# A change to a kernel

A Trainium2 kernel in raw Bass. Each change is traced through the code before it is run; then its result is given, and at the end why.

## The inputs

The reference program's inputs, by name, type and shape:

~~~text
dense_ctx: float32 [2048, 16]
ids: int32 [2048, 27]
tbl_0: float32 [1250, 128]
tbl_1: float32 [1000, 128]
tbl_2: float32 [1250, 128]
tbl_3: float32 [1250, 128]
tbl_4: float32 [1250, 128]
tbl_5: float32 [1250, 128]
tbl_6: float32 [125000, 128]
tbl_7: float32 [12500, 128]
tbl_8: float32 [1000, 128]
tbl_9: float32 [1250, 128]
tbl_10: float32 [12500, 128]
tbl_11: float32 [1250, 128]
tbl_12: float32 [1000, 128]
tbl_13: float32 [1250, 128]
tbl_14: float32 [12500, 128]
tbl_15: float32 [12500, 128]
tbl_16: float32 [12500, 128]
tbl_17: float32 [1000, 128]
tbl_18: float32 [1000, 128]
tbl_19: float32 [1250, 128]
tbl_20: float32 [1000, 128]
tbl_21: float32 [1250, 128]
tbl_22: float32 [1000, 128]
tbl_23: float32 [1250, 128]
tbl_24: float32 [1000, 128]
tbl_25: float32 [1250, 128]
tbl_26: float32 [1250, 128]
W_top1: float32 [367, 512]
b_top1: float32 [512]
W_top2: float32 [512, 256]
b_top2: float32 [256]
W_top3: float32 [256, 1]
~~~

## The kernel

This version passes the check below.

~~~python
from contextlib import ExitStack
import numpy as np
import concourse.bass as bass
from concourse import mybir
P = 128
FEATURES = 27
DIM = 128
BATCH = 2048
CTX = 16
HID1, HID2 = 512, 256
TILES = BATCH // P
GROUP = 2
GROUPS = TILES // GROUP
WIDE = GROUP * P
QUAD = 32
QUADS = P // QUAD
SLOT = 7
UNIT_SETS = 8
UNIT = UNIT_SETS * QUADS
UNITS = WIDE // UNIT
SMALL_ROWS = 1000
CHUNKS = 8
ROWS_P = SMALL_ROWS // CHUNKS
SMALL = 8
LARGE = FEATURES - SMALL
TURNS = (LARGE + 3) // 4
GROUP_TURNS = SMALL // 2 + GROUP * TURNS
PER_BANK = GROUP_TURNS // 2
CTX_AT = P - QUAD
def turn_slots(k):
    return min(4, LARGE - 4 * k)
def small_turn(k):
    return k // 2 if k < SMALL // 2 else k // 2 + TURNS
def tile_turn(s, k):
    return SMALL // 4 + k if s == 0 else SMALL // 2 + TURNS + k
def tower(nc, ids, ids_small, large_tables, small_tables, ctx_t, w1_upper, w1_lower, b1, w2, b2, w3, out):
    fp32, fp32r, int32 = mybir.dt.float32, mybir.dt.float32r, mybir.dt.int32
    ACT = mybir.ActivationFunctionType
    ALU = mybir.AluOpType
    with ExitStack() as stack:
        def sb(name, shape, dt=fp32):
            return stack.enter_context(nc.sbuf_tensor(name, shape, dt))
        def sem(name):
            return stack.enter_context(nc.semaphore(name))
        ids_sb = sb("ids_sb", [P, TILES * LARGE], int32)
        ids_now = sb("ids_now", [P, GROUP, LARGE], int32)
        rows = sb("rows", [P, GROUP, LARGE, DIM])
        side = sb("side", [P, BATCH])
        ids_row = sb("ids_row", [SMALL, WIDE], fp32r)
        picks = sb("picks", [SMALL, SMALL, P], fp32r)
        row_no = sb("row_no", [P, CHUNKS])
        raw = sb("raw", [P, 2, CHUNKS * DIM])
        low_h = sb("low_h", [P, HID1], fp32r)
        low_raw = sb("low_raw", [P, HID1])
        row_int = sb("row_int", [P, CHUNKS], int32)
        table_h = sb("table_h", [P, SMALL, CHUNKS, DIM], fp32r)
        table_l = sb("table_l", [P, SMALL, CHUNKS, DIM], fp32r)
        onehot = sb("onehot", [P, 2, CHUNKS, WIDE], fp32r)
        emb = sb("emb", [P, WIDE, QUAD])
        inter_h = sb("inter_h", [P, SLOT, WIDE], fp32r)
        inter_l = sb("inter_l", [P, SLOT, WIDE], fp32r)
        hid1 = sb("hid1", [P, HID1 // P, WIDE])
        hid2 = sb("hid2", [P, HID2 // P, WIDE])
        w1_sb = sb("w1_sb", [P, SLOT, HID1], fp32r)
        w2_sb = sb("w2_sb", [P, HID1 // P, HID2])
        w3_sb = sb("w3_sb", [P, HID2 // P])
        b1_sb = sb("b1_sb", [P, HID1 // P])
        b2_sb = sb("b2_sb", [P, HID2 // P])
        ident = sb("ident", [P, P])
        y_sb = sb("y_sb", [P, TILES])
        ps_t = [stack.enter_context(nc.psum_tensor(f"ps_t{i}", [P, 4 * P], fp32)) for i in range(2)]
        ps_g = [stack.enter_context(nc.psum_tensor(f"ps_g{i}", [P, UNIT_SETS, P], fp32)) for i in range(2)]
        ps_h = stack.enter_context(nc.psum_tensor("ps_h", [P, 2, WIDE], fp32))
        ps_i = stack.enter_context(nc.psum_tensor("ps_i", [P, 2, WIDE], fp32))
        ids_in = sem("ids_in")
        ids_staged = sem("ids_staged")
        pool_passed = sem("pool_passed")
        ids_small_in = sem("ids_small_in")
        ctx_in = sem("ctx_in")
        weights_in = sem("weights_in")
        raw_in = [sem(f"raw_in_{i}") for i in range(2)]
        raw_high = sem("raw_high")
        raw_used = sem("raw_used")
        const_zero = sem("const_zero")
        const_made = sem("const_made")
        pads_zero = sem("pads_zero")
        picks_made = sem("picks_made")
        row_no_made = sem("row_no_made")
        low_made = sem("low_made")
        ids_row_ready = sem("ids_row_ready")
        ids_spread = sem("ids_spread")
        onehot_ready = [sem(f"onehot_ready_{i}") for i in range(2)]
        onehot_used = [sem(f"onehot_used_{i}") for i in range(2)]
        rows_in = [[sem(f"rows_in_{s}_{k}") for k in range(TURNS)] for s in range(GROUP)]
        transposed = sem("transposed")
        turn_out = [sem(f"turn_out_{i}") for i in range(2)]
        unit_done = sem("unit_done")
        unit_high = sem("unit_high")
        unit_low = sem("unit_low")
        layer1_done = sem("layer1_done")
        layer1_out = sem("layer1_out")
        layer2_done = sem("layer2_done")
        layer2_out = sem("layer2_out")
        layer3_done = sem("layer3_done")
        layer3_out = sem("layer3_out")
        out_stored = sem("out_stored")
        def block_aps(u, j, q, inter):
            n = min(SLOT, FEATURES - q * SLOT)
            to = inter[QUAD * q:QUAD * (q + 1), 0:n, u * UNIT:(u + 1) * UNIT]
            of = ps_g[u % 2][QUAD * j:QUAD * (j + 1), :, j * FEATURES + q * SLOT:j * FEATURES + q * SLOT + n]
            return to.rearrange("p m (c b) -> p b c m", b=QUADS)[:, j], of
        def raw_arrived(n):
            return sum(16 if m < SMALL else 32 for m in range(n % 2, n + 1, 2))
        block = stack.enter_context(nc.Block())
        @block.sync
        def _(sp):
            sp.dma_start(ids_sb[:, :], ids).then_inc(ids_in, 16)
            sp.dma_start(side[0:SMALL, :].bitcast(int32), ids_small).then_inc(ids_small_in, 16)
            for n in range(SMALL + SLOT):
                if n >= 2:
                    sp.wait_ge(raw_used, n - 1)
                if n < SMALL:
                    sp.dma_start(raw[0:ROWS_P, n % 2, :], small_tables[n].rearrange("(p c) d -> p (c d)", c=CHUNKS)
                                 ).then_inc(raw_in[n % 2], 16)
                else:
                    j = n - SMALL
                    sp.dma_start(raw[:, n % 2, 0:HID1], w1_upper[:, j, :]).then_inc(raw_in[n % 2], 16)
                    sp.dma_start(raw[:, n % 2, HID1:2 * HID1], w1_lower[:, j, :]).then_inc(raw_in[n % 2], 16)
                if n == 0:
                    for copy in range(2):
                        sp.dma_start(side[CTX_AT + copy * CTX:CTX_AT + (copy + 1) * CTX, :], ctx_t
                                     ).then_inc(ctx_in, 16)
            sp.dma_start(w2_sb[:, :, :], w2).then_inc(weights_in, 16)
            sp.dma_start(b1_sb[:, :], b1).then_inc(weights_in, 16)
            sp.dma_start(b2_sb[:, :], b2).then_inc(weights_in, 16)
            sp.dma_start(w3_sb[:, :], w3).then_inc(weights_in, 16)
            sp.wait_ge(layer3_out, GROUPS + 1)
            sp.dma_start(out, y_sb[:, :]).then_inc(out_stored, 16)
            sp.wait_ge(out_stored, 16)
        @block.gpsimd
        def _(pool):
            def gather_tile(indices, s):
                for i in range(LARGE):
                    nc.gpsimd.indirect_dma_start(
                        rows[:, s, i, :], None, large_tables[i],
                        bass.IndirectOffsetOnAxis(ap=indices[:, i:i + 1], axis=0),
                    ).then_inc(rows_in[s][i // 4], 16)
            nc.gpsimd.memset(ident[:, :], 0.0).then_inc(const_zero, 1)
            nc.gpsimd.memset(hid1[0:SMALL, :, :], 0.0).then_inc(const_zero, 1)
            pool.wait_ge(const_zero, 2)
            nc.gpsimd.affine_select(out=ident[:, :], in_=ident[:, :], compare_op=ALU.not_equal, fill=1.0,
                                    base=0, pattern=[[-1, P]], channel_multiplier=1).then_inc(const_made, 1)
            block_of = hid1[0:SMALL, :, :].rearrange("p c d -> p (c d)").rearrange("p (k d) -> p k d", k=SMALL)
            nc.gpsimd.affine_select(out=block_of, in_=block_of, compare_op=ALU.not_equal, fill=1.0,
                                    base=0, pattern=[[-1, SMALL], [0, P]], channel_multiplier=1).then_inc(const_made, 1)
            nc.gpsimd.iota(row_int[:, :], pattern=[[1, CHUNKS]], base=0,
                           channel_multiplier=CHUNKS).then_inc(const_made, 1)
            pool.wait_ge(ids_in, 16)
            for s in range(GROUP):
                gather_tile(ids_sb[:, s * LARGE:(s + 1) * LARGE], s)
            with pool.Fori(1, GROUPS) as g:
                for s in range(GROUP):
                    pool.wait_ge(transposed, (g - 1) * (GROUP * TURNS) + (s + 1) * TURNS)
                    pool.sem_inc(pool_passed, 1)
                    nc.gpsimd.tensor_copy(ids_now[:, s, :], ids_sb[:, bass.ds(g * (GROUP * LARGE) + s * LARGE, LARGE)]
                                          ).then_inc(ids_staged, 1)
                    pool.wait_ge(ids_staged, (g - 1) * GROUP + (s + 1))
                    pool.sem_inc(pool_passed, 1)
                    gather_tile(ids_now[:, s, :], s)
        @block.tensor
        def _(pe):
            def spread_ids(k, g):
                for i in range(2):
                    last = nc.tensor.matmul(ps_i[:, i, :], picks[:, k + i, :], ids_row[:, :], start=True, stop=True)
                last.then_inc(ids_spread, 1)
            def look_up_small(k, g):
                turn = small_turn(k)
                pe.wait_ge(onehot_ready[k % 2], g * (SMALL // 2) + (k // 2 + 1))
                if k % 2 == 1 and k + 1 < SMALL:
                    spread_ids(k + 1, g)
                if k % 2 == 0:
                    pe.wait_ge(turn_out[turn % 2], g * PER_BANK + (turn // 2 + 1))
                to = ps_t[turn % 2][:, (k % 2) * WIDE:(k % 2 + 1) * WIDE]
                for c in range(CHUNKS):
                    for part in (table_h, table_l):
                        last = nc.tensor.matmul(to, part[0:ROWS_P, k, c, :], onehot[0:ROWS_P, k % 2, c, :],
                                                start=(c == 0 and part is table_h),
                                                stop=(c == CHUNKS - 1 and part is table_l))
                last.then_inc(onehot_used[k % 2], 1)
            def transpose_tile(s, g):
                for k in range(TURNS):
                    turn = tile_turn(s, k)
                    pe.wait_ge(rows_in[s][k], (g + 1) * (16 * turn_slots(k)))
                    pe.wait_ge(turn_out[turn % 2], g * PER_BANK + (turn // 2 + 1))
                    for i in range(turn_slots(k)):
                        last = nc.tensor.transpose(ps_t[turn % 2][:, i * P:(i + 1) * P], rows[:, s, 4 * k + i, :],
                                                   ident[:, :])
                    last.then_inc(transposed, 1)
            def layer1(c, g):
                if c == 0:
                    pe.wait_ge(unit_low, (g + 1) * UNITS + 2)
                    pe.wait_ge(layer3_out, g + 1)
                else:
                    pe.wait_ge(layer1_out, g * (HID1 // P) + c)
                for part in (inter_h, inter_l):
                    for j in range(SLOT):
                        last = nc.tensor.matmul(ps_h[:, c % 2, :], w1_sb[:, j, c * P:(c + 1) * P], part[:, j, :],
                                                start=(j == 0 and part is inter_h),
                                                stop=(j == SLOT - 1 and part is inter_l))
                last.then_inc(layer1_done, 1)
            def layer2(c, g):
                if c == 0:
                    pe.wait_ge(layer1_out, (g + 1) * (HID1 // P))
                else:
                    pe.wait_ge(layer2_out, g * (HID2 // P) + c)
                for j in range(HID1 // P):
                    last = nc.tensor.matmul(ps_h[:, c, :], w2_sb[:, j, c * P:(c + 1) * P], hid1[:, j, :],
                                            start=(j == 0), stop=(j == HID1 // P - 1))
                last.then_inc(layer2_done, 1)
            def layer3(g):
                pe.wait_ge(layer2_out, (g + 1) * (HID2 // P))
                for s in range(GROUP):
                    for j in range(HID2 // P):
                        last = nc.tensor.matmul(ps_h[:, 0, s:s + 1], hid2[:, j, s * P:(s + 1) * P], w3_sb[:, j:j + 1],
                                                start=(j == 0), stop=(j == HID2 // P - 1))
                last.then_inc(layer3_done, 1)
            layers_behind = {0: lambda g: layer1(0, g), 1: lambda g: layer1(1, g), 2: lambda g: layer1(2, g),
                             3: lambda g: layer1(3, g), 5: lambda g: layer2(0, g), 6: lambda g: layer2(1, g),
                             7: layer3}
            def look_up(g, first):
                for k in range(SMALL):
                    if first:
                        pe.wait_ge(raw_used, k + 1)
                    look_up_small(k, g)
                    if not first and k in layers_behind:
                        layers_behind[k](g - 1)
                    if k == SMALL // 2 - 1:
                        transpose_tile(0, g)
                transpose_tile(1, g)
            def multiply(g, last_group):
                if not last_group:
                    pe.wait_ge(ids_row_ready, g + 2)
                    spread_ids(0, g + 1)
                for i in range(2):
                    pe.wait_ge(turn_out[i], (g + 1) * PER_BANK + 1)
                for u in range(UNITS):
                    pe.wait_ge(unit_low, g * UNITS + (u + 1))
                    for c in range(UNIT_SETS):
                        b = u * UNIT + c * QUADS
                        last = nc.tensor.matmul(
                            ps_g[u % 2][:, c, 0:QUADS * FEATURES].rearrange("p (b f) -> p b f", b=QUADS),
                            emb[:, b:b + QUADS, :].rearrange("p b f -> p (b f)"),
                            emb[:, b:b + QUADS, 0:FEATURES], start=True, stop=True)
                    last.then_inc(unit_done, 1)
            pe.wait_ge(const_made, 3)
            pe.wait_ge(picks_made, 1)
            pe.wait_ge(ids_row_ready, 1)
            spread_ids(0, 0)
            look_up(0, True)
            pe.wait_ge(pads_zero, 1)
            multiply(0, False)
            pe.wait_ge(raw_used, SMALL + SLOT)
            pe.wait_ge(weights_in, 16 * 4)
            with pe.Fori(1, GROUPS - 1) as g:
                look_up(g, False)
                multiply(g, False)
            look_up(GROUPS - 1, False)
            multiply(GROUPS - 1, True)
            for c in range(HID1 // P):
                layer1(c, GROUPS - 1)
            for c in range(HID2 // P):
                layer2(c, GROUPS - 1)
            layer3(GROUPS - 1)
        @block.scalar
        def _(act):
            def copy_small(k, g):
                turn = small_turn(k)
                act.wait_ge(onehot_used[1], g * (SMALL // 2) + (k // 2 + 2))
                nc.scalar.copy(emb[:, :, LARGE + k:LARGE + k + 2], ps_t[turn % 2][:, :].rearrange("p (f b) -> p b f", f=2)
                               ).then_inc(turn_out[turn % 2], 1)
            def copy_tile(s, g):
                for k in range(TURNS):
                    turn, n = tile_turn(s, k), turn_slots(k)
                    act.wait_ge(transposed, g * (GROUP * TURNS) + (s * TURNS + k + 1))
                    nc.scalar.copy(emb[:, s * P:(s + 1) * P, 4 * k:4 * k + n],
                                   ps_t[turn % 2][:, 0:n * P].rearrange("p (f b) -> p b f", f=n)
                                   ).then_inc(turn_out[turn % 2], 1)
            def layer1_act(c, g):
                act.wait_ge(layer1_done, g * (HID1 // P) + (c + 1))
                nc.scalar.activation(hid1[:, c, :], ps_h[:, c % 2, :], ACT.Relu, bias=b1_sb[:, c:c + 1]
                                     ).then_inc(layer1_out, 1)
            def layer2_act(c, g):
                act.wait_ge(layer2_done, g * (HID2 // P) + (c + 1))
                nc.scalar.activation(hid2[:, c, :], ps_h[:, c, :], ACT.Relu, bias=b2_sb[:, c:c + 1]
                                     ).then_inc(layer2_out, 1)
            def layer3_act(g):
                act.wait_ge(layer3_done, g + 1)
                nc.scalar.copy(y_sb[:, bass.ds(g * GROUP, GROUP)], ps_h[:, 0, 0:GROUP]).then_inc(layer3_out, 1)
            layers_behind = {0: lambda g: layer1_act(0, g), 1: lambda g: layer1_act(1, g),
                             2: lambda g: layer1_act(2, g), 3: lambda g: layer1_act(3, g),
                             5: lambda g: layer2_act(0, g), 6: lambda g: layer2_act(1, g), 7: layer3_act}
            def look_up(g, first):
                for k in range(SMALL):
                    if k % 2 == 1:
                        copy_small(k - 1, g)
                    if not first and k in layers_behind:
                        layers_behind[k](g - 1)
                    if k == SMALL // 2 - 1:
                        copy_tile(0, g)
                copy_tile(1, g)
            def high_parts(g):
                for u in range(UNITS):
                    act.wait_ge(unit_done, g * UNITS + (u + 1))
                    if u == 0:
                        nc.scalar.copy(inter_h[CTX_AT:P, SLOT - 1, :], side[CTX_AT:P, bass.ds(g * WIDE, WIDE)])
                    for j in range(QUADS):
                        for q in range(QUADS):
                            to, of = block_aps(u, j, q, inter_h)
                            last = nc.scalar.copy(to, of)
                        last.then_inc(unit_high, 1)
            act.sem_inc(turn_out[0], 1)
            act.sem_inc(turn_out[1], 1)
            act.sem_inc(layer3_out, 1)
            for n in range(SMALL + SLOT):
                act.wait_ge(raw_in[n % 2], raw_arrived(n))
                if n < SMALL:
                    nc.scalar.copy(table_h[0:ROWS_P, n, :, :].rearrange("p c d -> p (c d)"), raw[0:ROWS_P, n % 2, :]
                                   ).then_inc(raw_high, 1)
                else:
                    nc.scalar.copy(w1_sb[:, n - SMALL, :], raw[:, n % 2, 0:HID1])
                    act.wait_ge(raw_used, n)
                    nc.scalar.copy(low_h[:, :], raw[:, n % 2, HID1:2 * HID1]).then_inc(raw_high, 1)
            act.wait_ge(ctx_in, 32)
            act.wait_ge(weights_in, 16 * 4)
            look_up(0, True)
            high_parts(0)
            with act.Fori(1, GROUPS - 1) as g:
                look_up(g, False)
                high_parts(g)
            look_up(GROUPS - 1, False)
            high_parts(GROUPS - 1)
            for c in range(HID1 // P):
                layer1_act(c, GROUPS - 1)
            for c in range(HID2 // P):
                layer2_act(c, GROUPS - 1)
            layer3_act(GROUPS - 1)
        @block.vector
        def _(dve):
            def cast_ids(g):
                nc.vector.tensor_copy(ids_row[:, :], side[0:SMALL, bass.ds(g * WIDE, WIDE)].bitcast(int32)
                                      ).then_inc(ids_row_ready, 1)
            def compare(k, g):
                dve.wait_ge(ids_spread, g * (SMALL // 2) + (k // 2 + 1))
                dve.wait_ge(onehot_used[k % 2], g * (SMALL // 2) + (k // 2 + 1))
                nc.vector.tensor_tensor(
                    onehot[0:ROWS_P, k % 2, :, :],
                    ps_i[0:ROWS_P, k % 2, :].unsqueeze(1).to_broadcast([ROWS_P, CHUNKS, WIDE]),
                    row_no[0:ROWS_P, :].unsqueeze(2).to_broadcast([ROWS_P, CHUNKS, WIDE]),
                    ALU.is_equal).then_inc(onehot_ready[k % 2], 1)
            def split_table(n):
                dve.wait_ge(raw_high, n + 1)
                nc.vector.tensor_tensor(
                    table_l[0:ROWS_P, n, :, :].rearrange("p c d -> p (c d)"), raw[0:ROWS_P, n % 2, :],
                    table_h[0:ROWS_P, n, :, :].rearrange("p c d -> p (c d)").bitcast(fp32),
                    ALU.subtract).then_inc(raw_used, 1)
            def split_weights(j):
                n = SMALL + j
                dve.wait_ge(raw_high, n + 1)
                nc.vector.tensor_tensor(low_raw[:, :], raw[:, n % 2, HID1:2 * HID1], low_h[:, :].bitcast(fp32),
                                        ALU.subtract).then_inc(low_made, 1)
                dve.wait_ge(low_made, j + 1)
                nc.vector.tensor_tensor(w1_sb[:, j, :], w1_sb[:, j, :].bitcast(fp32), low_raw[:, :], ALU.add
                                        ).then_inc(raw_used, 1)
            def low_parts(g, last_group):
                for u in range(UNITS):
                    for j in range(QUADS):
                        dve.wait_ge(unit_high, g * (UNITS * QUADS) + (u * QUADS + j + 1))
                        if u == 0 and j == 0:
                            nc.vector.tensor_tensor(
                                inter_l[CTX_AT:P, SLOT - 1, :], side[CTX_AT:P, bass.ds(g * WIDE, WIDE)],
                                inter_h[CTX_AT:P, SLOT - 1, :].bitcast(fp32), ALU.subtract)
                        for q in range(QUADS):
                            to, of = block_aps(u, j, q, inter_l)
                            high, _ = block_aps(u, j, q, inter_h)
                            last = nc.vector.tensor_tensor(to, of, high.bitcast(fp32), ALU.subtract)
                    last.then_inc(unit_low, 1)
                    if not last_group and u in (1, 4):
                        compare(u // 4, g + 1)
            dve.sem_inc(onehot_used[0], 1)
            dve.sem_inc(onehot_used[1], 1)
            dve.sem_inc(unit_low, 2)
            dve.wait_ge(const_made, 3)
            nc.vector.tensor_copy(picks[:, :, :], hid1[0:SMALL, :, :].rearrange("p c d -> p (c d)")
                                  .rearrange("p (k d) -> p k d", k=SMALL)).then_inc(picks_made, 1)
            nc.vector.tensor_copy(row_no[:, :], row_int[:, :]).then_inc(row_no_made, 1)
            dve.wait_ge(ids_small_in, 16)
            cast_ids(0)
            nc.vector.memset(emb[:, :, FEATURES:QUAD], 0.0).then_inc(pads_zero, 1)
            dve.wait_ge(row_no_made, 1)
            for k in range(SMALL - 2):
                compare(k, 0)
                split_table(k)
            for k in range(SMALL - 2, SMALL):
                split_table(k)
            for j in range(SLOT):
                split_weights(j)
            for k in range(SMALL - 2, SMALL):
                compare(k, 0)
            cast_ids(1)
            dve.wait_ge(ctx_in, 32)
            low_parts(0, False)
            with dve.Fori(1, GROUPS - 1) as g:
                for k in range(2, SMALL):
                    compare(k, g)
                cast_ids(g + 1)
                low_parts(g, False)
            for k in range(2, SMALL):
                compare(k, GROUPS - 1)
            low_parts(GROUPS - 1, True)
def spread_rows(w_top1, order):
    upper = np.zeros((P, SLOT, HID1), w_top1.dtype)
    lower = np.zeros((P, SLOT, HID1), w_top1.dtype)
    place = np.argsort(order)
    first, second = (place[i] for i in np.triu_indices(FEATURES, k=1))
    n, m = np.minimum(first, second), np.maximum(first, second)
    upper[QUAD * (m // SLOT) + n, m % SLOT] = w_top1[:len(first)]
    lower[QUAD * (n // SLOT) + m, n % SLOT] = w_top1[:len(first)]
    upper[CTX_AT:CTX_AT + CTX, SLOT - 1] = w_top1[len(first):]
    lower[CTX_AT + CTX:P, SLOT - 1] = w_top1[len(first):]
    return upper, lower
def kernel(**inputs):
    import concourse.bacc as bacc
    from concourse.bass_utils import run_bass_kernel_spmd
    nc = bacc.Bacc("TRN2", target_bir_lowering=False, num_devices=1)
    arrays = {}
    def dram(name, a):
        arrays[name] = a = np.ascontiguousarray(a)
        return nc.dram_tensor(name, a.shape, mybir.dt.from_np(a.dtype), kind="ExternalInput").ap()
    x = {name: np.asarray(a) for name, a in inputs.items()}
    tables = [x[f"tbl_{f}"] for f in range(FEATURES)]
    small = [f for f in range(FEATURES) if len(tables[f]) == SMALL_ROWS]
    large = [f for f in range(FEATURES) if len(tables[f]) != SMALL_ROWS]
    upper, lower = spread_rows(x["W_top1"], large + small)
    out = nc.dram_tensor("y", (BATCH, 1), mybir.dt.float32, kind="ExternalOutput").ap()
    by_tile = x["ids"].reshape(P, TILES, FEATURES)
    tower(
        nc,
        dram("ids", by_tile[:, :, large].reshape(P, TILES * LARGE)),
        dram("ids_small", by_tile[:, :, small].transpose(2, 1, 0).reshape(SMALL, BATCH)),
        [dram(f"tbl_{f}", tables[f]) for f in large],
        [dram(f"tbl_{f}", tables[f]) for f in small],
        dram("dense_ctx", x["dense_ctx"].reshape(P, TILES, CTX).transpose(2, 1, 0).reshape(CTX, BATCH)),
        dram("w1_upper", upper),
        dram("w1_lower", lower),
        dram("b1", x["b_top1"].reshape(HID1 // P, P).T),
        dram("w2", x["W_top2"].reshape(HID1 // P, P, HID2).transpose(1, 0, 2)),
        dram("b2", x["b_top2"].reshape(HID2 // P, P).T),
        dram("w3", x["W_top3"].reshape(HID2 // P, P).T),
        out.rearrange("(p t) o -> p (t o)", p=P),
    )
    results = run_bass_kernel_spmd(nc, [arrays], core_ids=[0]).results[0]
    return results["y"]
~~~

## The check

Each version is built for the chip and then run in the instruction-level simulator with its race detector on. The run must end, and the outputs must be finite and agree with the reference within bounds. A version can fail by a data race, a semaphore race, a deadlock, NaN or inf, wrong values, a read of memory that it has not written, or a refusal by the build. The simulator fills memory that was never written with NaN and refuses most reads of bytes that still belong to an earlier tile.

## Change 1, to the kernel above

~~~diff
--- before.py
+++ after.py
@@ -11,6 +11,7 @@
 TILES = BATCH // P
 GROUP = 2
 GROUPS = TILES // GROUP
+PAIRS = (GROUPS - 2) // 2
 WIDE = GROUP * P
 QUAD = 32
 QUADS = P // QUAD
@@ -29,10 +30,14 @@
 CTX_AT = P - QUAD
 def turn_slots(k):
     return min(4, LARGE - 4 * k)
+ORDER = [("tile", 0, 0)]
+for i in range(SMALL // 2):
+    ORDER += [("tile", 0, i + 1), ("small", 2 * i)]
+ORDER += [("tile", 1, k) for k in range(TURNS)]
 def small_turn(k):
-    return k // 2 if k < SMALL // 2 else k // 2 + TURNS
+    return ORDER.index(("small", k - k % 2))
 def tile_turn(s, k):
-    return SMALL // 4 + k if s == 0 else SMALL // 2 + TURNS + k
+    return ORDER.index(("tile", s, k))
 def tower(nc, ids, ids_small, large_tables, small_tables, ctx_t, w1_upper, w1_lower, b1, w2, b2, w3, out):
     fp32, fp32r, int32 = mybir.dt.float32, mybir.dt.float32r, mybir.dt.int32
     ACT = mybir.ActivationFunctionType
@@ -50,17 +55,17 @@
         picks = sb("picks", [SMALL, SMALL, P], fp32r)
         row_no = sb("row_no", [P, CHUNKS])
         raw = sb("raw", [P, 2, CHUNKS * DIM])
-        low_h = sb("low_h", [P, HID1], fp32r)
-        low_raw = sb("low_raw", [P, HID1])
         row_int = sb("row_int", [P, CHUNKS], int32)
         table_h = sb("table_h", [P, SMALL, CHUNKS, DIM], fp32r)
         table_l = sb("table_l", [P, SMALL, CHUNKS, DIM], fp32r)
         onehot = sb("onehot", [P, 2, CHUNKS, WIDE], fp32r)
         emb = sb("emb", [P, WIDE, QUAD])
-        inter_h = sb("inter_h", [P, SLOT, WIDE], fp32r)
-        inter_l = sb("inter_l", [P, SLOT, WIDE], fp32r)
+        inter_h = sb("inter_h", [P, 2, SLOT, WIDE], fp32r)
+        inter_l = sb("inter_l", [P, 2, SLOT, WIDE], fp32r)
         hid1 = sb("hid1", [P, HID1 // P, WIDE])
         hid2 = sb("hid2", [P, HID2 // P, WIDE])
+        low_h = inter_h[:, 1, 0:HID1 // WIDE, :].rearrange("p m b -> p (m b)")
+        low_raw = hid2[:, :, :].rearrange("p c b -> p (c b)")
         w1_sb = sb("w1_sb", [P, SLOT, HID1], fp32r)
         w2_sb = sb("w2_sb", [P, HID1 // P, HID2])
         w3_sb = sb("w3_sb", [P, HID2 // P])
@@ -187,16 +192,15 @@
                                                 start=(c == 0 and part is table_h),
                                                 stop=(c == CHUNKS - 1 and part is table_l))
                 last.then_inc(onehot_used[k % 2], 1)
-            def transpose_tile(s, g):
-                for k in range(TURNS):
-                    turn = tile_turn(s, k)
-                    pe.wait_ge(rows_in[s][k], (g + 1) * (16 * turn_slots(k)))
-                    pe.wait_ge(turn_out[turn % 2], g * PER_BANK + (turn // 2 + 1))
-                    for i in range(turn_slots(k)):
-                        last = nc.tensor.transpose(ps_t[turn % 2][:, i * P:(i + 1) * P], rows[:, s, 4 * k + i, :],
-                                                   ident[:, :])
-                    last.then_inc(transposed, 1)
-            def layer1(c, g):
+            def transpose(s, k, g):
+                turn = tile_turn(s, k)
+                pe.wait_ge(rows_in[s][k], (g + 1) * (16 * turn_slots(k)))
+                pe.wait_ge(turn_out[turn % 2], g * PER_BANK + (turn // 2 + 1))
+                for i in range(turn_slots(k)):
+                    last = nc.tensor.transpose(ps_t[turn % 2][:, i * P:(i + 1) * P], rows[:, s, 4 * k + i, :],
+                                               ident[:, :])
+                last.then_inc(transposed, 1)
+            def layer1(c, g, parity):
                 if c == 0:
                     pe.wait_ge(unit_low, (g + 1) * UNITS + 2)
                     pe.wait_ge(layer3_out, g + 1)
@@ -204,7 +208,7 @@
                     pe.wait_ge(layer1_out, g * (HID1 // P) + c)
                 for part in (inter_h, inter_l):
                     for j in range(SLOT):
-                        last = nc.tensor.matmul(ps_h[:, c % 2, :], w1_sb[:, j, c * P:(c + 1) * P], part[:, j, :],
+                        last = nc.tensor.matmul(ps_h[:, c % 2, :], w1_sb[:, j, c * P:(c + 1) * P], part[:, parity, j, :],
                                                 start=(j == 0 and part is inter_h),
                                                 stop=(j == SLOT - 1 and part is inter_l))
                 last.then_inc(layer1_done, 1)
@@ -224,50 +228,58 @@
                         last = nc.tensor.matmul(ps_h[:, 0, s:s + 1], hid2[:, j, s * P:(s + 1) * P], w3_sb[:, j:j + 1],
                                                 start=(j == 0), stop=(j == HID2 // P - 1))
                 last.then_inc(layer3_done, 1)
-            layers_behind = {0: lambda g: layer1(0, g), 1: lambda g: layer1(1, g), 2: lambda g: layer1(2, g),
-                             3: lambda g: layer1(3, g), 5: lambda g: layer2(0, g), 6: lambda g: layer2(1, g),
-                             7: layer3}
-            def look_up(g, first):
-                for k in range(SMALL):
-                    if first:
-                        pe.wait_ge(raw_used, k + 1)
-                    look_up_small(k, g)
-                    if not first and k in layers_behind:
-                        layers_behind[k](g - 1)
-                    if k == SMALL // 2 - 1:
-                        transpose_tile(0, g)
-                transpose_tile(1, g)
-            def multiply(g, last_group):
-                if not last_group:
+            def multiply(u, g):
+                pe.wait_ge(unit_low, g * UNITS + (u + 1))
+                for c in range(UNIT_SETS):
+                    b = u * UNIT + c * QUADS
+                    last = nc.tensor.matmul(
+                        ps_g[u % 2][:, c, 0:QUADS * FEATURES].rearrange("p (b f) -> p b f", b=QUADS),
+                        emb[:, b:b + QUADS, :].rearrange("p b f -> p (b f)"),
+                        emb[:, b:b + QUADS, 0:FEATURES], start=True, stop=True)
+                last.then_inc(unit_done, 1)
+            def group(g, parity, first=False, final=False):
+                for kind, *which in ORDER:
+                    if kind == "tile":
+                        transpose(*which, g)
+                        if which == [1, 1] and not first:
+                            layer1(0, g - 1, 1 - parity)
+                        if which == [1, 3] and not first:
+                            layer1(1, g - 1, 1 - parity)
+                    else:
+                        for k in (which[0], which[0] + 1):
+                            if first:
+                                pe.wait_ge(raw_used, k + 1)
+                            look_up_small(k, g)
+                if not final:
                     pe.wait_ge(ids_row_ready, g + 2)
                     spread_ids(0, g + 1)
+                if not first:
+                    layer1(2, g - 1, 1 - parity)
                 for i in range(2):
                     pe.wait_ge(turn_out[i], (g + 1) * PER_BANK + 1)
                 for u in range(UNITS):
-                    pe.wait_ge(unit_low, g * UNITS + (u + 1))
-                    for c in range(UNIT_SETS):
-                        b = u * UNIT + c * QUADS
-                        last = nc.tensor.matmul(
-                            ps_g[u % 2][:, c, 0:QUADS * FEATURES].rearrange("p (b f) -> p b f", b=QUADS),
-                            emb[:, b:b + QUADS, :].rearrange("p b f -> p (b f)"),
-                            emb[:, b:b + QUADS, 0:FEATURES], start=True, stop=True)
-                    last.then_inc(unit_done, 1)
+                    multiply(u, g)
+                    if not first:
+                        if u == 1:
+                            layer1(3, g - 1, 1 - parity)
+                        if u in (2, 4):
+                            layer2(u // 4, g - 1)
+                        if u == 5:
+                            layer3(g - 1)
             pe.wait_ge(const_made, 3)
             pe.wait_ge(picks_made, 1)
             pe.wait_ge(ids_row_ready, 1)
             spread_ids(0, 0)
-            look_up(0, True)
             pe.wait_ge(pads_zero, 1)
-            multiply(0, False)
+            group(0, 0, first=True)
             pe.wait_ge(raw_used, SMALL + SLOT)
             pe.wait_ge(weights_in, 16 * 4)
-            with pe.Fori(1, GROUPS - 1) as g:
-                look_up(g, False)
-                multiply(g, False)
-            look_up(GROUPS - 1, False)
-            multiply(GROUPS - 1, True)
+            with pe.Fori(0, PAIRS) as pair:
+                group(pair * 2 + 1, 1)
+                group(pair * 2 + 2, 0)
+            group(GROUPS - 1, 1, final=True)
             for c in range(HID1 // P):
-                layer1(c, GROUPS - 1)
+                layer1(c, GROUPS - 1, 1)
             for c in range(HID2 // P):
                 layer2(c, GROUPS - 1)
             layer3(GROUPS - 1)
@@ -278,13 +290,12 @@
                 act.wait_ge(onehot_used[1], g * (SMALL // 2) + (k // 2 + 2))
                 nc.scalar.copy(emb[:, :, LARGE + k:LARGE + k + 2], ps_t[turn % 2][:, :].rearrange("p (f b) -> p b f", f=2)
                                ).then_inc(turn_out[turn % 2], 1)
-            def copy_tile(s, g):
-                for k in range(TURNS):
-                    turn, n = tile_turn(s, k), turn_slots(k)
-                    act.wait_ge(transposed, g * (GROUP * TURNS) + (s * TURNS + k + 1))
-                    nc.scalar.copy(emb[:, s * P:(s + 1) * P, 4 * k:4 * k + n],
-                                   ps_t[turn % 2][:, 0:n * P].rearrange("p (f b) -> p b f", f=n)
-                                   ).then_inc(turn_out[turn % 2], 1)
+            def copy_tile(s, k, g):
+                turn, n = tile_turn(s, k), turn_slots(k)
+                act.wait_ge(transposed, g * (GROUP * TURNS) + (s * TURNS + k + 1))
+                nc.scalar.copy(emb[:, s * P:(s + 1) * P, 4 * k:4 * k + n],
+                               ps_t[turn % 2][:, 0:n * P].rearrange("p (f b) -> p b f", f=n)
+                               ).then_inc(turn_out[turn % 2], 1)
             def layer1_act(c, g):
                 act.wait_ge(layer1_done, g * (HID1 // P) + (c + 1))
                 nc.scalar.activation(hid1[:, c, :], ps_h[:, c % 2, :], ACT.Relu, bias=b1_sb[:, c:c + 1]
@@ -296,28 +307,35 @@
             def layer3_act(g):
                 act.wait_ge(layer3_done, g + 1)
                 nc.scalar.copy(y_sb[:, bass.ds(g * GROUP, GROUP)], ps_h[:, 0, 0:GROUP]).then_inc(layer3_out, 1)
-            layers_behind = {0: lambda g: layer1_act(0, g), 1: lambda g: layer1_act(1, g),
-                             2: lambda g: layer1_act(2, g), 3: lambda g: layer1_act(3, g),
-                             5: lambda g: layer2_act(0, g), 6: lambda g: layer2_act(1, g), 7: layer3_act}
-            def look_up(g, first):
-                for k in range(SMALL):
-                    if k % 2 == 1:
-                        copy_small(k - 1, g)
-                    if not first and k in layers_behind:
-                        layers_behind[k](g - 1)
-                    if k == SMALL // 2 - 1:
-                        copy_tile(0, g)
-                copy_tile(1, g)
-            def high_parts(g):
+            def high_parts(u, g, parity):
+                act.wait_ge(unit_done, g * UNITS + (u + 1))
+                for j in range(QUADS):
+                    for q in range(QUADS):
+                        to, of = block_aps(u, j, q, inter_h[:, parity])
+                        last = nc.scalar.copy(to, of)
+                    last.then_inc(unit_high, 1)
+            def group(g, parity, first=False):
+                for kind, *which in ORDER:
+                    if kind == "small":
+                        copy_small(*which, g)
+                        continue
+                    copy_tile(*which, g)
+                    if which == [1, 1] and not first:
+                        layer1_act(0, g - 1)
+                    if which == [1, 3] and not first:
+                        layer1_act(1, g - 1)
+                nc.scalar.copy(inter_h[CTX_AT:P, parity, SLOT - 1, :], side[CTX_AT:P, bass.ds(g * WIDE, WIDE)])
+                if not first:
+                    layer1_act(2, g - 1)
                 for u in range(UNITS):
-                    act.wait_ge(unit_done, g * UNITS + (u + 1))
-                    if u == 0:
-                        nc.scalar.copy(inter_h[CTX_AT:P, SLOT - 1, :], side[CTX_AT:P, bass.ds(g * WIDE, WIDE)])
-                    for j in range(QUADS):
-                        for q in range(QUADS):
-                            to, of = block_aps(u, j, q, inter_h)
-                            last = nc.scalar.copy(to, of)
-                        last.then_inc(unit_high, 1)
+                    high_parts(u, g, parity)
+                    if not first:
+                        if u == 1:
+                            layer1_act(3, g - 1)
+                        if u in (2, 4):
+                            layer2_act(u // 4, g - 1)
+                        if u == 5:
+                            layer3_act(g - 1)
             act.sem_inc(turn_out[0], 1)
             act.sem_inc(turn_out[1], 1)
             act.sem_inc(layer3_out, 1)
@@ -329,16 +347,14 @@
                 else:
                     nc.scalar.copy(w1_sb[:, n - SMALL, :], raw[:, n % 2, 0:HID1])
                     act.wait_ge(raw_used, n)
-                    nc.scalar.copy(low_h[:, :], raw[:, n % 2, HID1:2 * HID1]).then_inc(raw_high, 1)
+                    nc.scalar.copy(low_h, raw[:, n % 2, HID1:2 * HID1]).then_inc(raw_high, 1)
             act.wait_ge(ctx_in, 32)
             act.wait_ge(weights_in, 16 * 4)
-            look_up(0, True)
-            high_parts(0)
-            with act.Fori(1, GROUPS - 1) as g:
-                look_up(g, False)
-                high_parts(g)
-            look_up(GROUPS - 1, False)
-            high_parts(GROUPS - 1)
+            group(0, 0, first=True)
+            with act.Fori(0, PAIRS) as pair:
+                group(pair * 2 + 1, 1)
+                group(pair * 2 + 2, 0)
+            group(GROUPS - 1, 1)
             for c in range(HID1 // P):
                 layer1_act(c, GROUPS - 1)
             for c in range(HID2 // P):
@@ -366,25 +382,25 @@
             def split_weights(j):
                 n = SMALL + j
                 dve.wait_ge(raw_high, n + 1)
-                nc.vector.tensor_tensor(low_raw[:, :], raw[:, n % 2, HID1:2 * HID1], low_h[:, :].bitcast(fp32),
+                nc.vector.tensor_tensor(low_raw, raw[:, n % 2, HID1:2 * HID1], low_h.bitcast(fp32),
                                         ALU.subtract).then_inc(low_made, 1)
                 dve.wait_ge(low_made, j + 1)
-                nc.vector.tensor_tensor(w1_sb[:, j, :], w1_sb[:, j, :].bitcast(fp32), low_raw[:, :], ALU.add
+                nc.vector.tensor_tensor(w1_sb[:, j, :], w1_sb[:, j, :].bitcast(fp32), low_raw, ALU.add
                                         ).then_inc(raw_used, 1)
-            def low_parts(g, last_group):
+            def low_parts(g, parity, final=False):
                 for u in range(UNITS):
                     for j in range(QUADS):
                         dve.wait_ge(unit_high, g * (UNITS * QUADS) + (u * QUADS + j + 1))
                         if u == 0 and j == 0:
                             nc.vector.tensor_tensor(
-                                inter_l[CTX_AT:P, SLOT - 1, :], side[CTX_AT:P, bass.ds(g * WIDE, WIDE)],
-                                inter_h[CTX_AT:P, SLOT - 1, :].bitcast(fp32), ALU.subtract)
+                                inter_l[CTX_AT:P, parity, SLOT - 1, :], side[CTX_AT:P, bass.ds(g * WIDE, WIDE)],
+                                inter_h[CTX_AT:P, parity, SLOT - 1, :].bitcast(fp32), ALU.subtract)
                         for q in range(QUADS):
-                            to, of = block_aps(u, j, q, inter_l)
-                            high, _ = block_aps(u, j, q, inter_h)
+                            to, of = block_aps(u, j, q, inter_l[:, parity])
+                            high, _ = block_aps(u, j, q, inter_h[:, parity])
                             last = nc.vector.tensor_tensor(to, of, high.bitcast(fp32), ALU.subtract)
                     last.then_inc(unit_low, 1)
-                    if not last_group and u in (1, 4):
+                    if not final and u in (1, 4):
                         compare(u // 4, g + 1)
             dve.sem_inc(onehot_used[0], 1)
             dve.sem_inc(onehot_used[1], 1)
@@ -408,15 +424,16 @@
                 compare(k, 0)
             cast_ids(1)
             dve.wait_ge(ctx_in, 32)
-            low_parts(0, False)
-            with dve.Fori(1, GROUPS - 1) as g:
-                for k in range(2, SMALL):
-                    compare(k, g)
-                cast_ids(g + 1)
-                low_parts(g, False)
+            low_parts(0, 0)
+            with dve.Fori(0, PAIRS) as pair:
+                for now, parity in ((pair * 2 + 1, 1), (pair * 2 + 2, 0)):
+                    for k in range(2, SMALL):
+                        compare(k, now)
+                    cast_ids(now + 1)
+                    low_parts(now, parity)
             for k in range(2, SMALL):
                 compare(k, GROUPS - 1)
-            low_parts(GROUPS - 1, True)
+            low_parts(GROUPS - 1, 1, final=True)
 def spread_rows(w_top1, order):
     upper = np.zeros((P, SLOT, HID1), w_top1.dtype)
     lower = np.zeros((P, SLOT, HID1), w_top1.dtype)
~~~

### Trace

**Step 1. Inventory of the diff.**
- `PAIRS = (8 - 2) // 2 = 3` is new.
- `ORDER` is new; `small_turn` and `tile_turn` index it. It decides which `ps_t` bank and which `turn_out` value each turn uses.
- `low_h` and `low_raw` lose their own tensors and become views of `inter_h[:, 1, 0:2, :]` and `hid2`. `inter_h` and `inter_l` gain a dimension of 2.
- PE: `transpose_tile` becomes `transpose(s, k, g)`; `layer1` takes a parity; `look_up` and the old `multiply` become `group`. The layers move to tile-1 turns and between units. The `pads_zero` wait moves ahead of the first group, and the loop runs over pairs.
- ACT: `copy_tile` is per turn, the context copy moves before the first `unit_done` wait, and `group` mirrors PE.
- DVE: `split_weights` uses the views, `low_parts` takes a parity, and the loop runs over pairs. The prologue lines of DVE and the raw loop of ACT keep their order.

**Step 2. Turn numbers.** `ORDER` gives tile(0,0)=0, tile(0,1)=1, small 0=2, tile(0,2)=3, small 2=4, tile(0,3)=5, small 4=6, tile(0,4)=7, small 6=8, and tile(1,0..4)=9..13. That is 14 turns, equal to `GROUP_TURNS = 4 + 10`, and `PER_BANK` is 7. Even turns 0 to 12 are seven on bank 0; odd turns 1 to 13 are seven on bank 1. `small_turn(1)` uses `k - k % 2`, so both halves share turn 2. ACT walks the same `ORDER`, so each bank's `turn_out` climbs in turn order. The numbering is consistent.

**Step 3. Does SBUF still hold everything?** Bytes per partition: ids_sb 1216, ids_now 152, rows 19456, side 8192, ids_row 1024, picks 4096, row_no 32, raw 8192, row_int 32, table_h and table_l 65536, onehot 16384, emb 32768, inter_h and inter_l 28672, hid1 4096, hid2 2048, w1_sb 14336, w2_sb 4096, w3 8, b1 16, b2 8, ident 512, y_sb 64. The sum is 210936. The Trainium skill's SBUF page leaves about 208 KiB after the descriptor scratch. The margin is about 1,900 bytes, enough for padding of the few small tensors. PSUM stays at 2 + 4 + 1 + 1 = 8 banks.

**Step 4. Are the views legal?** `inter_h[:, 1, 0:HID1 // WIDE, :]` is two adjacent rows of 256, so `p (m b)` is 512 contiguous elements of fp32r. `hid2` is 2 × 256 fp32, again 512. Both start at partition 0 and step one row per partition. Widths match `raw[:, n % 2, HID1:2 * HID1]`. Nothing here stops the build.

**Step 5. First trip of PE.** After `const_made`, `picks_made` and `ids_row_ready`, PE runs `spread_ids(0, 0)`, so `ids_spread` becomes 1. Then comes `pe.wait_ge(pads_zero, 1)`. DVE issues the pad memset after `cast_ids(0)` and needs nothing from PE for it, so that moved wait is met.

`group(0, 0, first=True)` begins:
- `transpose(0, 0, 0)`: turn 0, `turn_out[0] >= 1`, met by `act.sem_inc(turn_out[0], 1)`. `rows_in[0][0] >= 64` comes from the Pool gathers, which run before the Pool's loop.
- `transpose(0, 1, 0)`: turn 1, `turn_out[1] >= 1`, met.
- `look_up_small(0, 0)`: turn 2. `onehot_ready[0] >= 1` is due from `compare(0, 0)`. `raw_used >= 1` comes from `split_table(0)`. Then `pe.wait_ge(turn_out[turn % 2], g * PER_BANK + (turn // 2 + 1))` asks for `turn_out[0] >= 2`.

The second increment of `turn_out[0]` is the one on ACT's `copy_tile(0, 0, 0)`. Can ACT reach it while PE stands here?

**Step 6. ACT's position.** Before `group(0, 0, first=True)` ACT runs `for n in range(SMALL + SLOT)`, 15 trips, each waiting on `raw_in[n % 2]`. SP issues load n only after `sp.wait_ge(raw_used, n - 1)`. So trip 4 needs load 4, which needs `raw_used >= 3`. That third increment is DVE's `split_table(2)`.

**Step 7. DVE's position.** The prologue loop is `compare(k, 0)` then `split_table(k)` for k = 0..5.
- k=0: `ids_spread >= 1`, `onehot_used[0] >= 1`, both met; `split_table(0)` gives `raw_used` = 1.
- k=1: `ids_spread >= 1`, `onehot_used[1] >= 1`, met; `raw_used` = 2.
- k=2: `ids_spread >= 0 + (2 // 2 + 1) = 2`. The only source of the second increment is `spread_ids(2, 0)`, called in `look_up_small(1, 0)` under `if k % 2 == 1 and k + 1 < SMALL`. It also asks `onehot_used[0] >= 2`, which is the increment on the last matmul of `look_up_small(0, 0)`.

Both lie behind PE's stalled wait in PE's own stream.

**Step 8. The cycle, closed.** PE waits for `turn_out[0] >= 2` (value 1), held by ACT. ACT waits for the arrival of raw load 4, held by SP. SP waits for `raw_used >= 3` (value 2), held by DVE. DVE waits for `ids_spread >= 2` (value 1), held by PE. Might another increment help? `turn_out` is touched only by the two initial `sem_inc` and by ACT's copies; `ids_spread` only by PE; `raw_used` only by DVE's splits. Pool touches none of them. Every engine's stream is in program order, so no timing escapes.

**Step 9. Was that present in the old order?** The old turns 0 and 1 were small 0 and small 2, and both waits were for 1. PE passed k=0..3 without ACT and issued `spread_ids(2)` and `spread_ids(4)`. `compare` up to k=5 could then finish; its waits top out at `ids_spread >= 3` and `onehot_used[i] >= 3`. All splits followed, ACT left the raw loop, and only then did turn 2 need ACT. The two tile turns now placed first use up both free banks.

**Step 10. Remaining places, briefly.** The Pool waits on `transposed` still see tile 0's five increments, then tile 1's five. `layer1(0, g - 1, 1 - parity)` reads the other half of `inter_h` and `inter_l`, which `low_parts(g)` does not write. The pair loop covers groups 1..6, and the tail group 7 has parity 1. The low views are last used in `split_weights`; the real `inter_h` parity 1 is written in group 1, after DVE's `low_parts(0, 0)`, and `hid2` later still. Apart from the Pool's first wait on `transposed`, none of these is reached.

**Step 11. Weighing.** No build refusal was found, and the operations before the stall are ordered by their waits. The cycle in the first group is certain on every schedule, with PE at the first small lookup. The forecast is that the run stops in deadlock before any layer runs.

Verdict before the run: it deadlocks (chance of passing: 2 in 100).

### Result

The version deadlocked.

~~~text
DeadlockException: Deadlock detected!
simulate(): machine quiescent with 49 timeline(s) still parked — deadlock:
  core 0 I-1974: parked on SemWait { wait: SyncWait { sync_type: semaphore, id: 106, ant_name: Some("raw_in_0"), wait_mode: sem_ge_imm, wait_value: Some(48), wait_reg: None }, receive_overhead_ns: 8 }
  core 0 I-237: parked on SemWait { wait: SyncWait { sync_type: semaphore, id: 132, ant_name: Some("transposed"), wait_mode: sem_ge_reg, wait_value: None, wait_reg: Some("Pool_tmp_234") }, receive_overhead_ns: 8 }
  core 0 I-2911: parked on SemWait { wait: SyncWait { sync_type: semaphore, id: 117, ant_name: Some("ids_spread"), wait_mode: sem_ge_imm, wait_value: Some(2), wait_reg: None }, receive_overhead_ns: 11 }
[cut]
~~~

## Trying a fix

Step 8 found this cycle. `raw_in_0` at 48 is ACT's trip n=4, `ids_spread` at 2 is DVE's `compare(2, 0)`, and `transposed` is the Pool's wait behind PE; the other parked entries are cut. The repair must free the splits, and so ACT's raw loop, from PE.

~~~diff
--- before.py
+++ after.py
@@ -414,12 +414,9 @@
             nc.vector.memset(emb[:, :, FEATURES:QUAD], 0.0).then_inc(pads_zero, 1)
             dve.wait_ge(row_no_made, 1)
-            for k in range(SMALL - 2):
-                compare(k, 0)
-                split_table(k)
-            for k in range(SMALL - 2, SMALL):
+            for k in range(SMALL):
                 split_table(k)
             for j in range(SLOT):
                 split_weights(j)
-            for k in range(SMALL - 2, SMALL):
+            for k in range(SMALL):
                 compare(k, 0)
             cast_ids(1)
~~~

The fifteen splits now wait only on `raw_high`, so SP, ACT and DVE finish the raw loads without PE, and ACT then copies turn 0. `compare(7, 0)` still precedes `cast_ids(1)`, so `ids_row` stays safe. No count or space total changes. The risk is a fault in the later groups that never ran: parity, the banks of `ps_h` and the layer positions. Their waits recount cleanly, so a pass is likely. Chance of passing: 88 in 100.

The patched version passed the check.

The pass confirms that the ring is gone, and in the simulator it clears the later groups, which the forecast held open; the patched version was not run on a chip. It cures the fault. It moves `compare(0, 0)` and `compare(1, 0)` behind the splits, though both could stay ahead of them. The forecast's "wait only on `raw_high`" is false: `split_weights` also waits on `low_made`, which DVE itself increments. Its "must free the splits" is too strong: in the kernel before the change the splits do wait behind PE, and there is no ring, since PE's first lookups need no ACT bank copy.

## Why change 1 failed

The deciding rule comes from the code: each engine meets its waits in its own program order, and four waits, each held by the next engine, form a ring that no timing opens. Before the change, small 0 and small 2 held turns 0 and 1, so PE reached `spread_ids(4, 0)` without any ACT bank copy. A chip would hang too, by the same semaphore counts (not run on a chip).

The trace in hindsight. Steps 5 to 8 decided it, naming all four engines of the ring. The waits of PE and of SP are not in the printed part of the message; they follow from the code.

Step 9 is false in "PE passed k=0..3 without ACT": `pe.wait_ge(raw_used, k + 1)` needs DVE's splits, which need ACT's `raw_high`. What PE did not need there was an ACT copy out of `ps_t`. Its "only then did turn 2 need ACT" is false too: PE could already wait at turn 2 while ACT was in its raw loop, and this was harmless because no split left to run needed anything behind that wait.

The SBUF sum recounts to 210936, margin about 1,900. The patched version settles steps 3, 4 and 10 for the simulator: the build accepts space and views, and no race was reported on the reused bytes.

To carry over. When turns on shared PSUM banks are reordered, walk the first group with the initial semaphore credits and list what each engine's prologue must finish before it can free a bank; a prologue that interleaves waits on the consumer can close a ring.
